# A change to a kernel

A Trainium2 kernel in raw Bass. Each change is traced through the code before it is run; then its result is given, and at the end why.

## The inputs

The reference program's inputs, by name, type and shape:

~~~text
x: float32 [8, 256, 512]
ctx_2048: float32 [8, 256, 512]
L0_xattn_Wh: float32 [4, 128, 128]
L0_xattn_wg_w: float32 [512, 512]
L0_xattn_wo_w: float32 [512, 512]
L0_xattn_gn_gamma: float32 [512]
L0_xattn_gn_beta: float32 [512]
L0_ffn_w1: float32 [1408, 512]
L0_ffn_w2: float32 [512, 1408]
L0_ffn_w3: float32 [1408, 512]
L1_xattn_Wi: float32 [1536, 16]
L1_xattn_bi: float32 [16]
L1_xattn_Wf: float32 [1536, 16]
L1_xattn_bf: float32 [16]
L1_xattn_ln_scale: float32 [512]
L1_ffn_norm_w: float32 [512]
L1_ffn_gate_w: float32 [32, 512]
L1_ffn_w13: float32 [32, 512, 512]
L1_ffn_w2: float32 [32, 256, 512]
L1_ffn_shared_gate_w: float32 [512, 256]
L1_ffn_shared_up_w: float32 [512, 256]
L1_ffn_shared_down_w: float32 [256, 512]
~~~

## The kernel

This version passes the check below. Parts that the changes do not touch are left out, as marked.

~~~python
from contextlib import ExitStack, contextmanager
import numpy as np
import concourse.bass as bass
from concourse import mybir
ALU = mybir.AluOpType
ACT = mybir.ActivationFunctionType
AX = mybir.AxisListType
F32 = mybir.dt.float32
F32R = mybir.dt.float32r
BF16 = mybir.dt.bfloat16
I32 = mybir.dt.int32
U32 = mybir.dt.uint32
ds = bass.ds
P = 128
B, S, D = 8, 256, 512
KD = D // P
CB = S // P
T = B * S
NT = T // P
# ... lines 20 to 33 left out
NE, TOPK, FI = 32, 4, 256
# ... lines 35 to 39 left out
class Steps:
    def __init__(self, eng, sem):
        self.eng, self.sem, self.n, self.base = eng, sem, 0, 0
    def did(self, ins):
        ins.then_inc(self.sem, 1)
        self.n += 1
    def settle(self):
        self.eng.wait_ge(self.sem, self.base + self.n)
# ... lines 48 to 51 left out
    def loop(self, lo, hi, per):
        before = self.n
# ... lines 54 to 58 left out
def shape_constants():
# ... lines 60 to 65 left out
    first = dect[:P].reshape(P, H0 * S)
# ... lines 67 to 69 left out
    ident = np.eye(P, dtype=np.float32)
    future = np.where(r[:, None] <= r[None, :], 0.0, MASKED).astype(np.float32)
    before = (r[:, None] < r[None, :]).astype(np.float32)
# ... lines 73 to 78 left out
def program(nc, a, out, upto=99):
    with ExitStack() as top:
        held = [ExitStack(), []]
        def sem(name):
            held[1].append(held[0].enter_context(nc.semaphore(name)))
            return held[1][-1]
# ... lines 85 to 97 left out
        def psum(st, name, shape, dt=F32):
            return st.enter_context(nc.psum_tensor(name, shape, dt))
        def sbuf(st, name, shape, dt=F32):
            return st.enter_context(nc.sbuf_tensor(name, shape, dt))
        x = sbuf(top, "x_res", [P, NT, D])
        ident = sbuf(top, "ident", [P, P])
        powers = sbuf(top, "powers", [P, 2])
        x_rows = a["x"].rearrange("b (c p) d -> p (b c) d", p=P)
        y_d = [scratch_dram(f"y_d{s}", [T + P + NE, D]) for s in range(2)]
        ctx_rows = a["ctx_2048"].rearrange("b (c p) d -> p (b c) d", p=P)
        with ExitStack() as st:
# ... lines 109 to 111 left out
            with ExitStack() as sr:
                retention(nc, sr, sem, sbuf, psum, a, x, x_rows, ctx_rows, ident, powers, tern, w_mean, raw, upto)
            if upto >= 2:
                bit_ffn(nc, st, sem, sbuf, psum, x, ident, powers, tern, w_mean)
        clear_semaphores()
        if upto >= 3:
            with ExitStack() as st:
                mlstm(nc, st, sem, sbuf, psum, scratch_dram, a, x, ctx_rows, ident, powers, upto)
        if upto >= 4:
            with ExitStack() as st:
                experts(nc, st, sem, sbuf, psum, scratch_dram, y_d, a, x, ident, powers, out)
# ... lines 123 to 130 left out
class Norm:
# ... lines 132 to 149 left out
    def power(self, pool, powers, n, lanes):
        pool.wait_ge(self.var_ready, n)
        self.nc.gpsimd.tensor_tensor(self.rstd[:, 0:lanes], self.ve[:, 0:lanes],
                                     powers[:, 0:1].to_broadcast([P, lanes]), ALU.pow).then_inc(self.rstd_ready, 1)
def retention(nc, st, sem, sbuf, psum, a, x, x_rows, ctx_rows, ident, powers, tern, w_mean, raw, upto):
# ... lines 155 to 165 left out
    def load_raw(eng, j, dst):
        src = a[f"L0_ffn_{names[j]}"].rearrange("(j p) d -> p j d", p=P)
        eng.dma_start(dst[:].rearrange("p (j d) -> p j d", j=src.shape[1]), src).then_inc(raw_in[j], 16)
# ... lines 169 to 171 left out
    def mean(pool, steps, j):
# ... lines 173 to 176 left out
        nc.gpsimd.tensor_tensor(wrec[:, j:j + 1], m, powers[:, 1:2], ALU.pow).then_inc(mean_ready, 1)
# ... lines 178 to 187 left out
    with ExitStack() as sa:
# ... lines 189 to 212 left out
        def _(sp):
            sp.dma_start(x[:, 0:CB, :], x_rows[:, 0:CB, :]).then_inc(x_in[0], 16)
            sp.dma_start(ident[:], a["consts"][:, C_ID:C_ID + P]).then_inc(ident_in, 16)
# ... lines 216 to 230 left out
        def _(pool):
            steps = Steps(pool, pool_step)
            nc.gpsimd.memset(zeros[:], 0.0).then_inc(fill_done, 1)
            nc.gpsimd.memset(powers[:, 0:1], -0.5).then_inc(fill_done, 1)
            nc.gpsimd.memset(powers[:, 1:2], -1.0).then_inc(fill_done, 1)
# ... lines 236 to 306 left out
        def _(pe):
# ... lines 308 to 321 left out
            def turn(dst, src, done):
                for k in range(KD):
                    last = nc.tensor.transpose(dst[:, k * P:(k + 1) * P], src[:, k * P:(k + 1) * P], ident[:])
                last.then_inc(done, 1)
# ... lines 326 to 371 left out
    with ExitStack() as sb_:
# ... lines 373 to 444 left out
        def _(act):
# ... lines 446 to 454 left out
            def rest(lo, hi):
                with act.Fori(lo, hi) as b:
                    act.wait_ge(p_ps, 2 * b)
                    batch(b)
# ... lines 459 to 496 left out
def bit_ffn(nc, st, sem, sbuf, psum, x, ident, powers, tern, w_mean):
# ... lines 498 to 548 left out
    def after(eng, semaphore, value):
        if not isinstance(value, int) or value > 0:
            eng.wait_ge(semaphore, value)
# ... lines 552 to 587 left out
    def _(pe):
# ... lines 589 to 624 left out
        def tile(t, par):
# ... lines 626 to 629 left out
            more = not isinstance(t, int) or t + 1 < NT
# ... lines 631 to 634 left out
            if not first:
                if more:
# ... lines 637 to 642 left out
        tiles(pe.Fori, tile, tile, tile)
# ... lines 644 to 646 left out
    def _(act):
        for n, (pieces, dst) in enumerate(jobs):
            if n % 2:
                act.wait_ge(wt_ps, n + 1)
                nc.scalar.copy(dst, (tab, tbb)[n % 2][:, 0:len(pieces), :]).then_inc(wt_sb[n % 2], 1)
# ... lines 652 to 663 left out
        def copy_x(t, par):
            act.wait_ge(xqt_ps, t + 1)
            nc.scalar.copy(xqt[:, par], tbb[:, 0:KD, :]).then_inc(xqt_sb, 1)
# ... lines 667 to 672 left out
        def copy_h(t):
            act.wait_ge(hta_ps, t + 1)
            nc.scalar.copy(hqt[:, 0:KA, :], tab[:, 0:KA, :]).then_inc(hta_sb, 1)
            act.wait_ge(htb_ps, t + 1)
            nc.scalar.copy(hqt[:, KA:KF, :], tbb[:, 0:KF - KA, :]).then_inc(htb_sb, 1)
        def tile(t, par):
            inner = not isinstance(t, int)
# ... lines 680 to 696 left out
        tiles(act.Fori, tile, tile, tile)
# ... lines 698 to 700 left out
    def _(dve):
        steps = Steps(dve, dve_step)
        nc.vector.tensor_copy(identb[:], ident[:]).then_inc(idb_ready, 1)
# ... lines 704 to 742 left out
        def tile(t, par):
            inner = not isinstance(t, int)
# ... lines 745 to 768 left out
def mlstm(nc, st, sem, sbuf, psum, scratch_dram, a, x, ctx_rows, ident, powers, upto):
# ... lines 770 to 778 left out
    with ExitStack() as sa:
# ... lines 780 to 786 left out
        ring = [psum(sa, f"m_ring{i}", [P, 512]) for i in range(5)]
# ... lines 788 to 795 left out
        def _(sp):
# ... lines 797 to 815 left out
            with sp.Fori(0, B // 2 - 1) as i:
# ... lines 817 to 825 left out
        def _(pool):
            with pool.Fori(0, B) as b:
                norm.power(pool, powers, b + 1, CB)
        @block.vector
        def _(dve):
# ... lines 831 to 834 left out
            def normalise(b):
                norm.stats(steps, [x[:, ds(CB * b + c, 1), :] for c in range(CB)], LN_EPS)
                dve.wait_ge(norm.rstd_ready, b + 1)
                if not isinstance(b, int) or b:
# ... lines 839 to 842 left out
            def copies(b, u, i):
                if not isinstance(i, int) or i:
# ... lines 845 to 861 left out
        def _(act):
            def batch(b, u, i):
                if not isinstance(i, int) or i:
                    act.wait_ge(stored[u], 64 * i)
                for c in range(CB):
                    act.wait_ge(xt_ps, 2 * b + c + 1)
                    nc.scalar.copy(qt[:, u, :, c * P:(c + 1) * P],
# ... lines 869 to 874 left out
            with act.Fori(1, B // 2) as i:
# ... lines 876 to 878 left out
        def _(pe):
            def batch(b, u, i, first=False):
                for c in range(CB):
# ... lines 882 to 884 left out
                    for k in range(KD):
                        last = nc.tensor.transpose(ring[2 * c][:, k * P:(k + 1) * P], xn[:, c, k * P:(k + 1) * P], ident[:])
# ... lines 887 to 891 left out
                    for k in range(KD):
                        last = nc.tensor.transpose(ring[2 * c + 1][:, k * P:(k + 1) * P], cx[:, u, c, k * P:(k + 1) * P], ident[:])
# ... lines 894 to 906 left out
            with pe.Fori(1, B // 2) as i:
                for u in range(2):
                    batch(2 * i + u, u, i)
    with ExitStack() as sg:
        names = ("ig", "fg", "soft", "cum", "g", "m", "negm", "fl", "zero")
        ig, fg, soft, cum, g, m, negm, fl, zero = (sbuf(sg, "d_" + n, [BH, S]) for n in names)
        tg = psum(sg, "d_tg", [P, 512])
# ... lines 914 to 949 left out
        def _(pe):
            for n, (src, ready) in enumerate(((g, g_ready), (fl, fl_ready))):
                pe.wait_ge(ready, 1)
                for c in range(CB):
                    last = nc.tensor.transpose(tg[:, (2 * n + c) * P:(2 * n + c + 1) * P], src[:, c * P:(c + 1) * P], ident[:])
                last.then_inc(t_ps, 1)
    with ExitStack() as sh:
# ... lines 957 to 973 left out
        qk = psum(sh, "h_qk", [P, HG, 512])
        pvb = [psum(sh, f"h_pv{i}", [P, CB, HG + WIDE - 1, W]) for i in range(2)]
        cst_in = sem("h_cst_in")
        ld = [sem(f"h_ld{u}") for u in range(2)]
        (fills, dve_step, g_staged, v_staged, masked, d_ready, qk_ps, c_ready, pv_ps, h_sb, h_read, hc_in, hc_ready,
         sq_ready, var_ready, rs_ready, pool_step, x_added) = (
            sem("h_" + n) for n in ("fills", "dve_step", "g_staged", "v_staged", "masked", "d_ready", "qk_ps",
# ... lines 981 to 984 left out
        OPEN = 2
        HH = HG // 2
        def after(eng, semaphore, value):
            if not isinstance(value, int) or value > 0:
                eng.wait_ge(semaphore, value)
        def batches(eng, first, middle, last):
            first(0, 0, 0)
            with eng(0, B // 2 - 1) as i:
# ... lines 993 to 996 left out
        def _(sp):
# ... lines 998 to 1012 left out
            with sp.Fori(0, B // 2 - 1) as i:
# ... lines 1014 to 1017 left out
        def _(pool):
            steps = Steps(pool, pool_step)
            nc.gpsimd.memset(va[:], 1.0).then_inc(fills, 1)
# ... lines 1021 to 1025 left out
            def finish(b, u):
# ... lines 1027 to 1033 left out
                nc.gpsimd.tensor_tensor(rs[:].rearrange("p c h -> p (c h)"), var[:].rearrange("p c h -> p (c h)"),
                                        powers[:, 0:1].to_broadcast([P, CB * NH]), ALU.pow).then_inc(rs_ready, 1)
# ... lines 1036 to 1039 left out
            for opened in (hc_ready, rs_ready, x_added):
                pool.sem_inc(opened, OPEN)
# ... lines 1042 to 1046 left out
        def _(act):
            def stage_g(b, m, u):
                act.wait_ge(ld[u], LOADS * m + LOADS)
                after(act, c_ready, 2 * NG * (b - 1))
                nc.scalar.copy(gst[:, u], g_t[:, :, ds(b * NH, NH)]).then_inc(g_staged, 1)
            def stage_v(b, u):
                nc.scalar.copy(va[:, u, :, 0:NH, 0:DH], cx[:, u].rearrange("p c (h e) -> p c h e", e=DH)).then_inc(v_staged, 1)
# ... lines 1054 to 1064 left out
            def take(b, k, u):
# ... lines 1066 to 1068 left out
                nc.scalar.copy(hr[:, u, :, HG * k:HG * (k + 1), :], pvb[k % 2][:, :, 0:HG, :]).then_inc(h_sb, 1)
# ... lines 1070 to 1073 left out
            def batch(b, m, u, first=False, final=False):
                for k in range(NG):
                    if k < NG - 1:
                        decays(b, k + 1, u)
                    elif not final:
# ... lines 1079 to 1086 left out
                if not final:
                    stage_v(b + 1, 1 - u)
            act.wait_ge(fills, 1)
# ... lines 1090 to 1092 left out
            batches(act.Fori, lambda *v: batch(*v, first=True), batch, lambda *v: batch(*v, final=True))
# ... lines 1094 to 1096 left out
        def _(pe):
# ... lines 1098 to 1129 left out
            batches(pe.Fori, lambda *v: batch(*v, first=True), batch, batch)
            values(B - 1, NG - 1, 1)
        @block.vector
        def _(dve):
# ... lines 1134 to 1169 left out
            def batch(b, m, u, first=False, final=False):
                for k in range(NG):
# ... lines 1172 to 1174 left out
                    elif not final:
# ... lines 1176 to 1180 left out
            dve.sem_inc(h_read, OPEN)
            dve.sem_inc(var_ready, OPEN)
            mask(0, 0, 0)
            mask(0, 1, 0)
            batches(lambda lo, hi: steps.loop(lo, hi, 12), lambda *v: batch(*v, first=True), batch,
                    lambda *v: batch(*v, final=True))
            divide(B - 1, 1)
            variance(B - 1)
def experts(nc, st, sem, sbuf, psum, scratch_dram, y_d, a, x, ident, powers, out):
    r_d = scratch_dram("r_d", [T, D + NE + 1])
    logits = sbuf(st, "logits", [P, NT, NE])
# ... lines 1192 to 1200 stand in the diff
    w2_in = [sem(f"w2_in{u}") for u in range(2)]
    def load_w13(eng, e, u):
        eng.dma_start(w13[:, u], a["L1_ffn_w13"][ds(e, 1)].rearrange("e (k p) f -> p (e k) f", p=P)).then_inc(w13_in[u], 16)
    def load_w2(eng, e, u):
        eng.dma_start(w2[:, u], a["L1_ffn_w2"][ds(e, 1)].rearrange("e (k p) f -> p (e k) f", p=P)).then_inc(w2_in[u], 16)
    with ExitStack() as sa:
# ... lines 1207 to 1221 left out
        tbank = [psum(sa, f"e_t{c}", [P, 512]) for c in range(CB)]
        lbank = psum(sa, "e_l", [P, 512])
        gbank = psum(sa, "e_g", [P, KI, S])
        ubank = psum(sa, "e_u", [P, KI, S])
        dbank = [psum(sa, f"e_d{c}", [P, D]) for c in range(CB)]
        norm = Norm(nc, sa, sem, sbuf, "ln3", CB)
        (e_in, w_in, gwt_ps, gwt_sb, dve_step, xl_ready, base_ready, ms_ready, me_ready, rr_ready, r_ready, r_free,
         r_ps, rt_sb, l_ps, l_sb, g_ps, u_ps, sil_ready, av_ready, d_ps, added) = (
            sem("e_" + n) for n in ("in", "w_in", "gwt_ps", "gwt_sb", "dve_step", "xl_ready", "base_ready", "ms_ready",
                                    "me_ready", "rr_ready", "r_ready", "r_free", "r_ps", "rt_sb", "l_ps", "l_sb",
                                    "g_ps", "u_ps", "sil_ready", "av_ready", "d_ps", "added"))
        r_out = [sem(f"e_r_out{u}") for u in range(2)]
        OPEN = 2
        block = sa.enter_context(nc.Block())
        @block.sync
        def _(sp):
# ... lines 1238 to 1246 left out
            sp.sem_inc(r_free, OPEN)
            with sp.Fori(0, B // 2) as i:
                for u in range(2):
                    b = 2 * i + u
                    sp.wait_ge(r_ready, b + 1)
                    sp.dma_start(r_d[ds(S * b, S), 0:D].rearrange("(c p) d -> p c d", p=P), r[:, u]).then_inc(r_out[u], 16)
                    sp.wait_ge(r_out[u], 16 * i + 16)
                    sp.sem_inc(r_free, 1)
        @block.gpsimd
        def _(pool):
            pool.sem_inc(base_ready, OPEN)
            with pool.Fori(0, B) as b:
                norm.power(pool, powers, b + 1, CB)
                pool.wait_ge(me_ready, b + 1)
                nc.gpsimd.tensor_tensor(rr[:], me[:], powers[:, 0:1].to_broadcast([P, CB]), ALU.pow).then_inc(rr_ready, 1)
# ... lines 1262 to 1265 left out
        def _(dve):
            steps = Steps(dve, dve_step)
            dve.sem_inc(av_ready, OPEN)
# ... lines 1269 to 1295 left out
            def residual(b):
# ... lines 1297 to 1301 left out
                last.then_inc(added, 1)
            dve.sem_inc(added, 1)
            dve.sem_inc(l_sb, 1)
# ... lines 1305 to 1317 left out
        def _(act):
            def squares(b):
                act.wait_ge(xl_ready, b + 1)
                for c in range(CB):
                    act.wait_ge(ms_ready, CB * b + c) if not (isinstance(b, int) and b == 0 and c == 0) else None
                    nc.scalar.activation(sq[:], xl[:, c, :], ACT.Square, accum_out=ms[:, c:c + 1]).then_inc(ms_ready, 1)
            def turned(b, u):
                act.wait_ge(r_ps, OPEN + b + 1)
                act.wait_ge(u_ps, OPEN + b - 1)
                for c in range(CB):
                    last = nc.scalar.copy(rt[:, u, :, c * P:(c + 1) * P], tbank[c][:].rearrange("p (k n) -> p k n", n=P))
                last.then_inc(rt_sb, 1)
# ... lines 1330 to 1333 left out
            act.sem_inc(sil_ready, OPEN)
            squares(0)
            turned(0, 0)
            squares(1)
            silu(0)
            turned(1, 1)
            with act.Fori(0, B // 2 - 1) as i:
                for u in range(2):
# ... lines 1342 to 1344 left out
                    turned(b + 1, u)
            silu(B - 1)
        @block.tensor
        def _(pe):
            pe.wait_ge(e_in, 32)
            for k in range(KD):
                last = nc.tensor.transpose(lbank[:, k * NE:(k + 1) * NE], gw[:, k * P:(k + 1) * P], ident[0:NE, 0:NE])
            last.then_inc(gwt_ps, 1)
            for opened in (r_ps, d_ps, u_ps):
                pe.sem_inc(opened, OPEN)
            pe.wait_ge(gwt_sb, 1)
            pe.wait_ge(w_in, 48)
            def turn(b, u):
                pe.wait_ge(r_ready, b + 1)
                for c in range(CB):
                    for k in range(KD):
                        last = nc.tensor.transpose(tbank[c][:, k * P:(k + 1) * P], r[:, u, c, k * P:(k + 1) * P], ident[:])
                last.then_inc(r_ps, 1)
# ... lines 1363 to 1377 left out
            def down(b, u):
                pe.wait_ge(av_ready, OPEN + b + 1)
                pe.wait_ge(added, b + 1)
# ... lines 1381 to 1385 left out
            turn(0, 0)
            up(0, 0)
            turn(1, 1)
            with pe.Fori(0, B // 2 - 1) as i:
                for u in range(2):
                    b = 2 * i + 1 + u
                    up(b, 1 - u)
                    turn(b + 1, u)
# ... lines 1394 to 1397 left out
    with ExitStack() as sr:
# ... lines 1399 to 1404 left out
        ef = sbuf(sr, "rt_ef", [P, NT, TOPK])
        ex = sbuf(sr, "rt_ex", [P, NT, NE])
        es = sbuf(sr, "rt_es", [P, NT])
        oh = sbuf(sr, "rt_oh", [P, TOPK, NT, NE])
# ... lines 1409 to 1412 left out
        prod = sbuf(sr, "rt_prod", [P, TOPK, NT, NE])
        pk = sbuf(sr, "rt_pk", [P, NT, TOPK])
        pi = sbuf(sr, "rt_pi", [P, NT, TOPK], I32)
        li = sbuf(sr, "rt_li", [P, NT, TOPK], I32)
        bi = sbuf(sr, "rt_bi", [P, NT, TOPK], I32)
        lo = sbuf(sr, "rt_lo", [P, NT * TOPK])
        hi = sbuf(sr, "rt_hi", [P, NT * TOPK])
        ohlo = sbuf(sr, "rt_ohlo", [P, 2, TOPK, P])
        ohhi = sbuf(sr, "rt_ohhi", [P, 2, TOPK, P])
        rank_bank = psum(sr, "rt_rank", [P, 512])
        cnt_bank = psum(sr, "rt_cnt", [P, 512])
# ... lines 1424 to 1430 stand in the diff
        ends = sbuf(sr, "rt_ends", [P, NE])
        past = sbuf(sr, "rt_past", [P, NE])
# ... lines 1433 to 1435 left out
        first = sbuf(sr, "rt_first", [P, 1])
# ... lines 1437 to 1440 left out
        lost = sbuf(sr, "rt_lost", [P, NT, NE])
# ... lines 1442 to 1451 left out
        empty = sbuf(sr, "rt_empty", [P, P])
        bef, iota, tok = cst[:, 0:P], cst[:, P:2 * P], cst[:, 2 * P:2 * P + NT]
# ... lines 1454 to 1460 stand in the diff
        @block.sync
        def _(sp):
            sp.dma_start(cst[:], a["consts"][:, C_BEF:C_ALL]).then_inc(cst_in, 16)
            sp.dma_start(y_d[0][0:T, :].rearrange("(c p) d -> p c d", p=P), x[:]).then_inc(base_out, 16)
            sp.wait_ge(fills, 3)
            sp.dma_start(y_d[1][0:T, :].rearrange("(p q) d -> p q d", p=P),
                         zero_row[:].unsqueeze(1).to_broadcast([P, NT, D])).then_inc(base_out, 16)
            sp.wait_ge(w_ready, 1)
            sp.dma_start(r_d[:, D:].rearrange("(t p) e -> p t e", p=P), weights[:]).then_inc(base_out, 16)
            for s in range(2):
                sp.dma_start(y_d[s][T + P:, :], zero_row[0:NE, :]).then_inc(base_out, 16)
            sp.wait_ge(base_out, 80)
        @block.gpsimd
        def _(pool):
            nc.gpsimd.memset(onesb[:], 1.0).then_inc(fills, 1)
            nc.gpsimd.memset(zerob[:], 0.0).then_inc(fills, 1)
            nc.gpsimd.memset(zero_row[:], 0.0).then_inc(fills, 1)
        @block.scalar
# ... lines 1479 to 1487 stand in the diff
            pe.wait_ge(fills, 2)
            nc.tensor.matmul(tab[:], zerob[:], zerob[:], start=True, stop=False, skip_group_check=True)
# ... lines 1490 to 1493 left out
            for n in range(4):
                last = nc.tensor.matmul(tile_bank[:, n], utile_w[:, n], ident[:], start=True, stop=True)
# ... lines 1496 to 1506 stand in the diff
                    for k in range(TOPK):
                        last = nc.tensor.matmul(tab[:], ohlo[:, u, k, :], ohhi[:, u, k, :], start=False, stop=False,
# ... lines 1509 to 1511 left out
            nc.tensor.transpose(turn_bank[:], token_of[:], ident[:]).then_inc(turn_ps, 1)
# ... lines 1513 to 1516 left out
        def _(dve):
# ... lines 1518 to 1528 left out
            steps.then(nc.vector.tensor_copy(ef[:], i8[:, :, 0:TOPK]))
            for k in range(TOPK):
# ... lines 1531 to 1544 left out
            dve.sem_inc(w_ready, 1)
# ... lines 1546 to 1553 left out
            steps.then(nc.vector.tensor_scalar(tiles_i[:], tiles_i[:], P.bit_length() - 1, None, ALU.arith_shift_right))
            steps.then(nc.vector.tensor_copy(tiles[:], tiles_i[:]))
            steps.then(nc.vector.tensor_tensor(tiles[:], tiles[:], over[:], ALU.add))
            steps.did(nc.vector.tensor_scalar(unit[:], tok[:, 0:1], float(T), None, ALU.add))
            steps.then(nc.vector.tensor_tensor_scan(ends[:], tiles[:], offs[:, 0, :], 0.0, ALU.add, ALU.add))
            steps.did(nc.vector.tensor_scalar(utile[:], ends[:, NE - 1:NE], -1.0, None, ALU.add))
            steps.did(nc.vector.tensor_tensor(starts[:], ends[:], tiles[:], ALU.subtract))
            steps.then(nc.vector.tensor_scalar(past[:], ends[:], unit[:], None, ALU.is_le))
# ... lines 1562 to 1568 stand in the diff
            steps.did(nc.vector.tensor_scalar(late[:], utile[:], float(RT), None, ALU.is_ge))
            steps.did(nc.vector.tensor_scalar(spare[:], first[:], float(P), None, ALU.add))
            steps.then(nc.vector.tensor_scalar(wcol[:], first[:], -1.0, float(NE), ALU.mult, ALU.add))
# ... lines 1572 to 1581 left out
            dve.sem_inc(mask_ready, 1)
# ... lines 1583 to 1587 left out
            steps.then(nc.vector.tensor_tensor(lost[:], offs[:], weights[:, :, 0:NE], ALU.mult))
            nc.vector.scalar_tensor_tensor(lost[:], lost[:], float(2 ** -20), mask[:], ALU.mult, ALU.mult).then_inc(lost_ready, 1)
            for k in range(TOPK):
                steps.did(nc.vector.tensor_tensor(prod[:, k], oh[:, k], pos[:], ALU.mult))
            steps.settle()
            for k in range(TOPK):
# ... lines 1594 to 1598 left out
            steps.then(nc.vector.tensor_scalar(bi[:], pi[:], P.bit_length() - 1, None, ALU.arith_shift_right))
            steps.did(nc.vector.tensor_copy(lo[:], flat(li)))
            steps.then(nc.vector.tensor_copy(hi[:], flat(bi)))
            with dve.Fori(0, NT // 2) as i:
                for u in range(2):
                    t = 2 * i + u
                    dve.wait_ge(hot_used, t + 1)
                    for k in range(TOPK):
                        c = ds(TOPK * t + k, 1)
# ... lines 1608 to 1614 left out
            steps.did(nc.vector.tensor_scalar(final_row[:], tile_bank[:, 2, :], lead[:], float(T), ALU.mult, ALU.add))
# ... lines 1616 to 1624 left out
            steps.did(nc.vector.tensor_copy(route[:, 0], token_of[:]))
            dve.wait_ge(same_ps, 1)
            steps.then(nc.vector.tensor_copy(route[:, 1], same_bank[:]))
    with ExitStack() as se:
# ... lines 1629 to 1649 stand in the diff
                                    "xt_hi", "xt_lo", "h_ps", "gs_ready", "av_ready", "at_ps", "at_hi", "at_lo",
                                    "eo_ps", "eo_sb"))
# ... lines 1652 to 1703 stand in the diff
                sp.wait_ge(w13_in[u], 16 * i + 16)
                sp.wait_ge(w2_in[u], 16 * i + 16)
                sp.sem_inc(w_ready, 1)
            with sp.Fori(0, NE // 2 - 1) as i:
# ... lines 1708 to 1712 left out
                    sp.wait_ge(w2_lo, e + 1)
                    load_w2(sp, e + 2, u)
            for u in range(2):
# ... lines 1716 to 1725 stand in the diff
                hi, lo = xt[s]
                pe.wait_ge(w13_lo, e + 1)
# ... lines 1728 to 1733 left out
            def turn_act(i, s):
                pe.wait_ge(av_ready, OPEN + 2 * i + s + 1)
                for f in range(KI):
                    last = nc.tensor.transpose(abank[s][:, f * P:(f + 1) * P], av[s][:, f * P:(f + 1) * P], ident[:])
                last.then_inc(at_ps, 1)
            def down(i, s, e, between=None):
# ... lines 1740 to 1743 left out
                pe.wait_ge(eo_sb, OPEN + 2 * i + s - 1)
                for f in range(KI):
                    nc.tensor.matmul(obank[s][:], hi[:, f, :], w2p[0][:, at, f, :], start=f == 0, stop=False)
                    nc.tensor.matmul(obank[s][:], hi[:, f, :], w2p[1][:, at, f, :], start=False, stop=False)
# ... lines 1748 to 1750 left out
                for f in range(KI):
                    last = nc.tensor.matmul(obank[s][:], lo[:, f, :], w2p[0][:, at, f, :], start=False, stop=f == KI - 1)
# ... lines 1753 to 1767 stand in the diff
                    for s in range(2):
                        up(i + 1, s, following[s])
            n = last_of(pe)
            first = experts_of(0)
# ... lines 1772 to 1787 stand in the diff
                act.wait_ge(av_ready, OPEN + 2 * i + s - 1)
                nc.scalar.activation(gs[s][:], hbank[s][:, 0:FI], ACT.Silu).then_inc(gs_ready, 1)
            def turned_act(i, s):
                act.wait_ge(at_ps, OPEN + 2 * i + s + 1)
# ... lines 1792 to 1815 stand in the diff
                return nc.vector.tensor_tensor(dst, src, hi.bitcast(F32), ALU.subtract)
            def turned(i, s):
                dve.wait_ge(xt_hi, 2 * i + s + 1)
                lo_part(xt[s][1][:], xbank[s][:].rearrange("p (k n) -> p k n", n=P), xt[s][0][:]).then_inc(xt_lo, 1)
# ... lines 1820 to 1828 left out
            def at_first_unit(j, code):
                with dve.If(code < (NE - 2) * STRIDE):
                    with dve.If(code % STRIDE == 0):
                        dve.wait_ge(eo_ps, OPEN + j)
                        split(code // STRIDE + 2)
            def gated(i, s):
                dve.wait_ge(gs_ready, 2 * i + s + 1)
                dve.wait_ge(at_ps, OPEN + 2 * i + s - 1)
                nc.vector.scalar_tensor_tensor(av[s][:], gs[s][:], rw[:, s:s + 1], hbank[s][:, FI:2 * FI],
                                               ALU.mult, ALU.mult).then_inc(av_ready, 1)
# ... lines 1839 to 1865 stand in the diff
            sem("c_" + n) for n in ("final_in", "final_ready", "lost_ps", "paired", "summed", "stored"))
        block = sc.enter_context(nc.Block())
        def rows(dram, c):
# ... lines 1869 to 1875 stand in the diff
                sp.wait_ge(summed, c + 1)
                sp.dma_start(rows(out.rearrange("b s d -> (b s) d"), c),
                             parts[:, 0, c * R:(c + 1) * R, :]).then_inc(stored, 16)
# ... lines 1879 to 1885 stand in the diff
        def _(pe):
            pe.wait_ge(final_ready, 1)
            for c in range(CH):
# ... lines 1889 to 1900 stand in the diff
                dve.wait_ge(part_in[c], 32)
                nc.vector.tensor_tensor(mine, mine, other, ALU.add).then_inc(paired, 1)
                dve.wait_ge(paired, c + 1)
                dve.wait_ge(lost_ps, c + 1)
                nc.vector.tensor_tensor(mine, mine, lost_y[c % 2][:], ALU.add).then_inc(summed, 1)
# ... lines 1906 to 1921 left out
~~~

## The check

Each version is built for the chip and then run in the instruction-level simulator with its race detector on. The run must end, and the outputs must be finite and agree with the reference within bounds. A version can fail by a data race, a semaphore race, a deadlock, NaN or inf, wrong values, a read of memory that it has not written, or a refusal by the build. The simulator fills memory that was never written with NaN and refuses most reads of bytes that still belong to an earlier tile. The race detector takes semaphore waits and drains, with what follows from them, as order. Queue order serves between TensorE's matmuls and transposes, except in the row-tile case below; on another engine it does not order a compute instruction's write after an earlier compute instruction's read, whatever the distance. It also counts as data races, when nothing orders them, two engines on one PSUM bank and 32-partition quadrant, reads included; two matmuls from different row tiles of one tiling mode into one bank and quadrant; and two Pool instructions in which different Q7 cores both read or both write the same 16 partitions, the cores being counted from each operand's start partition. A wait on an engine's compute instruction covers its earlier compute instructions. Most reads of SBUF or PSUM bytes last written under another tensor's name are refused, padding included.

## Change 1, to the kernel above

~~~diff
--- before.py
+++ after.py
@@ -1192,9 +1192,8 @@
     route = sbuf(st, "route", [P, 2, ROUTES], I32)
     unit_tile = sbuf(st, "unit_tile", [P, ROUTES], I32)
     unit_col = sbuf(st, "unit_col", [P, ROUTES], I32)
-    lost_t = sbuf(st, "lost_t", [NE, T])
+    lost_t = sbuf(st, "lost_t", [P, NT // 4, P])
     last_round = sbuf(st, "last_round", [P, 1], I32)
-    carry = sbuf(st, "carry", [P, 2])
     w13 = sbuf(st, "w13", [P, 2, KD, 2 * FI])
     w2 = sbuf(st, "w2", [P, 2, KI, D])
     w13_in = [sem(f"w13_in{u}") for u in range(2)]
@@ -1424,7 +1423,7 @@
         tab = psum(sr, "rt_tab", [P, P])
         turn_bank = psum(sr, "rt_turn", [P, P])
         tile_bank = psum(sr, "rt_tile", [P, 4, P])
-        lost_bank = [psum(sr, f"rt_lost{h}", [NE, 4 * P]) for h in range(2)]
+        lost_bank = psum(sr, "rt_lost_bank", [P, NT // 4, P])
         same_bank = psum(sr, "rt_same", [P, P])
         tiles = sbuf(sr, "rt_tiles", [P, NE])
         tiles_i = sbuf(sr, "rt_tiles_i", [P, NE], I32)
@@ -1454,7 +1453,7 @@
         cst_in, dve_step, step2, ex_in, ex_ready, mask_ready, ranked, hot_ready, hot_used, tile_ps = (
             sem("rt_" + n) for n in ("cst_in", "dve_step", "step2", "ex_in", "ex_ready", "mask_ready", "ranked",
                                      "hot_ready", "hot_used", "tile_ps"))
-        lost_ready, lost_ps, lost_sb = (sem("rt_" + n) for n in ("lost_ready", "lost_ps", "lost_sb"))
+        lost_ready, lost_ps = (sem("rt_" + n) for n in ("lost_ready", "lost_ps"))
         fills, base_out, w_ready, turn_ps, token_ready, turned_ready, same_ps = (
             sem("rt_" + n) for n in ("fills", "base_out", "w_ready", "turn_ps", "token_ready", "turned_ready", "same_ps"))
         block = sr.enter_context(nc.Block())
@@ -1479,9 +1478,8 @@
         def _(act):
             act.wait_ge(ex_in, 1)
             nc.scalar.activation(ex[:], ex[:], ACT.Exp).then_inc(ex_ready, 1)
-            for h in range(NT // 4):
-                act.wait_ge(lost_ps, h + 1)
-                nc.scalar.copy(lost_t[:, 4 * h * P:4 * (h + 1) * P], lost_bank[h % 2][:]).then_inc(lost_sb, 1)
+            act.wait_ge(lost_ps, 1)
+            nc.scalar.copy(lost_t[:], lost_bank[:])
         @block.tensor
         def _(pe):
             pe.sem_inc(hot_used, 2)
@@ -1496,11 +1494,8 @@
             last.then_inc(tile_ps, 1)
             pe.wait_ge(lost_ready, 1)
             for h in range(NT // 4):
-                if h >= 2:
-                    pe.wait_ge(lost_sb, h - 1)
-                for t in range(4):
-                    last = nc.tensor.transpose(lost_bank[h % 2][:, t * P:(t + 1) * P], lost[:, 4 * h + t, :], ident[:])
-                last.then_inc(lost_ps, 1)
+                last = nc.tensor.transpose(lost_bank[:, h, :], lost[:, 4 * h:4 * h + 4, :].rearrange("p t e -> p (t e)"), ident[:])
+            last.then_inc(lost_ps, 1)
             with pe.Fori(0, NT // 2) as i:
                 for u in range(2):
                     pe.wait_ge(hot_ready, 2 * i + u + 1)
@@ -1562,7 +1557,7 @@
             steps.did(nc.vector.tensor_copy(last_round[:], utile[:]))
             steps.did(nc.vector.tensor_reduce(first[:], past[:], AX.X, ALU.add))
             steps.then(nc.vector.tensor_tensor(tiles[:], past[:], tiles[:], ALU.mult))
-            steps.did(nc.vector.tensor_scalar(last_round[:], last_round[:], 1, None, ALU.arith_shift_right))
+            steps.did(nc.vector.tensor_scalar(last_round[:], last_round[:], 2, None, ALU.arith_shift_right))
             steps.then(nc.vector.tensor_reduce(utile[:], tiles[:], AX.X, ALU.add))
             steps.did(nc.vector.tensor_scalar(lead[:], unit[:], 0.0, None, ALU.is_equal))
             steps.then(nc.vector.tensor_tensor(utile[:], unit[:], utile[:], ALU.subtract))
@@ -1629,21 +1624,22 @@
         SPLIT = 3
         w13p = [sbuf(se, f"x_w13_{p}", [P, SPLIT, KD, 2 * FI], F32R) for p in ("hi", "lo")]
         w2p = [sbuf(se, f"x_w2_{p}", [P, SPLIT, KI, D], F32R) for p in ("hi", "lo")]
-        ix = sbuf(se, "x_ix", [P, 2], I32)
-        ox = [sbuf(se, f"x_ox{s}", [P, 1], I32) for s in range(2)]
-        xg = [sbuf(se, f"x_g{s}", [P, D + NE + 1]) for s in range(2)]
+        ix = [sbuf(se, f"x_ix{q}", [P, 2], I32) for q in range(2)]
+        ox = [sbuf(se, f"x_ox{q}", [P, 2], I32) for q in range(2)]
+        xg = [[sbuf(se, f"x_g{q}{s}", [P, D + NE + 1]) for s in range(2)] for q in range(2)]
         rw = sbuf(se, "x_rw", [P, 2])
         xt = [[sbuf(se, f"x_t{s}_{p}", [P, KD, P], F32R) for p in ("hi", "lo")] for s in range(2)]
         gs = [sbuf(se, f"x_gs{s}", [P, FI]) for s in range(2)]
         av = [sbuf(se, f"x_av{s}", [P, FI]) for s in range(2)]
         avt = [[sbuf(se, f"x_avt{s}_{p}", [P, KI, P], F32R) for p in ("hi", "lo")] for s in range(2)]
-        eo = [sbuf(se, f"x_eo{s}", [P, D]) for s in range(2)]
+        eo = [[sbuf(se, f"x_eo{q}{s}", [P, D]) for s in range(2)] for q in range(2)]
         xbank = [psum(se, f"x_xb{s}", [P, D]) for s in range(2)]
         hbank = [psum(se, f"x_h{s}", [P, 2 * FI]) for s in range(2)]
         abank = [psum(se, f"x_ab{s}", [P, FI]) for s in range(2)]
         obank = [psum(se, f"x_o{s}", [P, D]) for s in range(2)]
-        got = [sem(f"x_got{s}") for s in range(2)]
+        got = [[sem(f"x_got{q}{s}") for s in range(2)] for q in range(2)]
         added = [sem(f"x_added{s}") for s in range(2)]
+        ticks = sem("x_ticks")
         (fills, ix_ready, ox_ready, rw_ready, w_ready, w13_hi, w13_lo, w2_hi, w2_lo, xt_ps, xt_hi, xt_lo, h_ps, gs_ready, av_ready,
          at_ps, at_hi, at_lo, eo_ps, eo_sb) = (
             sem("x_" + n) for n in ("fills", "ix_ready", "ox_ready", "rw_ready", "w_ready", "w13_hi", "w13_lo", "w2_hi", "w2_lo", "xt_ps",
@@ -1652,52 +1648,54 @@
         OPEN = 2
         block = se.enter_context(nc.Block())
         def last_of(eng):
-            return eng.value_load(last_round[0:1, 0:1], min_val=0, max_val=(T * TOPK // P + NE) // 2 - 1)
+            return eng.value_load(last_round[0:1, 0:1], min_val=0, max_val=(T * TOPK // P + NE) // 4 - 1)
         def code_of(eng, j):
             return eng.value_load(unit_tile[0:1, ds(j, 1)], min_val=0, max_val=NE * STRIDE - 1)
         def column_of(eng, j):
             return eng.value_load(unit_col[0:1, ds(j, 1)], min_val=0, max_val=NE)
         @block.gpsimd
         def _(pool):
-            for s in range(2):
-                nc.gpsimd.memset(xg[s][:], 0.0).then_inc(fills, 1)
-            pool.wait_ge(fills, 2)
-            def gathers(i, first=False):
-                if not first:
-                    pool.wait_ge(rw_ready, 2 * i)
-                nc.gpsimd.tensor_copy(ix[:], route[:, 1, ds(2 * i, 2)]).then_inc(ix_ready, 1)
-                pool.wait_ge(ix_ready, i + 1)
-                nc.gpsimd.tensor_tensor(carry[:, 0:1], powers[:, 0:1], powers[:, 0:1], ALU.mult)
+            for q in range(2):
+                for s in range(2):
+                    nc.gpsimd.memset(xg[q][s][:], 0.0).then_inc(fills, 1)
+            pool.wait_ge(fills, 4)
+            def gathers(r, q):
+                pool.wait_ge(ix_ready, r + 1)
+                if not isinstance(r, int) or r >= 2:
+                    pool.wait_ge(rw_ready, 2 * r - 2)
+                pool.sem_inc(ticks, 1)
                 for s in range(2):
                     nc.gpsimd.indirect_dma_start(
-                        out=xg[s][:], out_offset=None, in_=r_d,
-                        in_offset=bass.IndirectOffsetOnAxis(ap=ix[:, s:s + 1], axis=0),
-                        bounds_check=T - 1, oob_is_err=False).then_inc(got[s], 16)
-            def scatter(i, s, first=False):
-                if not first:
-                    pool.wait_ge(added[s], 16 * i)
-                j = 2 * i + s
-                nc.gpsimd.tensor_copy(ox[s][:], route[:, 0, ds(j, 1)]).then_inc(ox_ready, 1)
-                pool.wait_ge(ox_ready, j + 1)
-                pool.wait_ge(eo_sb, OPEN + j + 1)
-                nc.gpsimd.tensor_tensor(carry[:, s:s + 1], powers[:, 0:1], powers[:, 0:1], ALU.mult)
+                        out=xg[q][s][:], out_offset=None, in_=r_d,
+                        in_offset=bass.IndirectOffsetOnAxis(ap=ix[q][:, s:s + 1], axis=0),
+                        bounds_check=T - 1, oob_is_err=False).then_inc(got[q][s], 16)
+            def scatter(r, q, s):
+                if s == 0:
+                    pool.wait_ge(ox_ready, r + 1)
+                if not isinstance(r, int) or r:
+                    pool.wait_ge(added[s], 16 * r)
+                pool.wait_ge(eo_sb, OPEN + 2 * r + s + 1)
+                pool.sem_inc(ticks, 1)
                 nc.gpsimd.indirect_dma_start(
-                    out=y_d[s], out_offset=bass.IndirectOffsetOnAxis(ap=ox[s][:], axis=0),
-                    in_=eo[s][:], in_offset=None, bounds_check=T + P + NE - 1, compute_op=ALU.add).then_inc(added[s], 16)
-            gathers(0, first=True)
+                    out=y_d[s], out_offset=bass.IndirectOffsetOnAxis(ap=ox[q][:, s:s + 1], axis=0),
+                    in_=eo[q][s][:], in_offset=None, bounds_check=T + P + NE - 1, compute_op=ALU.add).then_inc(added[s], 16)
+            def round_of(r, q, more=True):
+                if more:
+                    gathers(r + 2, q)
+                scatter(r, q, 0)
+                scatter(r, q, 1)
             n = last_of(pool)
-            gathers(1)
-            gathers(2)
-            scatter(0, 0, first=True)
-            scatter(0, 1, first=True)
+            gathers(0, 0)
+            gathers(1, 1)
+            round_of(0, 0)
+            round_of(1, 1)
             with pool.Fori(1, n) as i:
-                gathers(i + 2)
-                scatter(i, 0)
-                scatter(i, 1)
-            scatter(n, 0)
-            scatter(n, 1)
+                round_of(2 * i, 0)
+                round_of(2 * i + 1, 1)
+            round_of(2 * n, 0)
+            round_of(2 * n + 1, 1, more=False)
             for s in range(2):
-                pool.wait_ge(added[s], 16 * n + 16)
+                pool.wait_ge(added[s], 32 * n + 32)
         @block.sync
         def _(sp):
             def arrived(i, u):
@@ -1716,10 +1714,10 @@
                 arrived(NE // 2 - 1, u)
         @block.tensor
         def _(pe):
-            def turn(i, s):
-                pe.wait_ge(got[s], 16 * i + 16)
+            def turn(n, q, s):
+                pe.wait_ge(got[q][s], 16 * n + 16)
                 for k in range(KD):
-                    last = nc.tensor.transpose(xbank[s][:, k * P:(k + 1) * P], xg[s][:, k * P:(k + 1) * P], ident[:])
+                    last = nc.tensor.transpose(xbank[s][:, k * P:(k + 1) * P], xg[q][s][:, k * P:(k + 1) * P], ident[:])
                 last.then_inc(xt_ps, 1)
             def up(i, s, e):
                 at = ds(e % SPLIT, 1)
@@ -1753,15 +1751,17 @@
                 last.then_inc(eo_ps, 1)
             for opened in (xt_ps, at_ps, eo_ps):
                 pe.sem_inc(opened, OPEN)
-            pe.wait_ge(fills, 2)
-            turn(0, 0)
-            turn(0, 1)
+            pe.wait_ge(fills, 4)
+            turn(0, 0, 0)
+            turn(0, 0, 1)
             def experts_of(i):
                 return [code_of(pe, 2 * i + s) // STRIDE for s in range(2)]
-            def rest(i, e, following=None):
+            def rest(n, q, e, following=None):
+                i = 2 * n + q
                 turn_act(i, 0)
-                turn(i + 1, 0)
-                turn(i + 1, 1)
+                if following:
+                    turn(n + q, 1 - q, 0)
+                    turn(n + q, 1 - q, 1)
                 down(i, 0, e[0], between=lambda: turn_act(i, 1))
                 down(i, 1, e[1])
                 if following:
@@ -1772,16 +1772,18 @@
             for s in range(2):
                 up(0, s, first[s])
             with pe.Fori(0, n) as i:
-                rest(i, experts_of(i), experts_of(i + 1))
-            rest(n, experts_of(n))
+                for q in range(2):
+                    rest(i, q, experts_of(2 * i + q), experts_of(2 * i + q + 1))
+            rest(n, 0, experts_of(2 * n), experts_of(2 * n + 1))
+            rest(n, 1, experts_of(2 * n + 1))
         @block.scalar
         def _(act):
-            def turned(i, s, first=False):
+            def turned(i, q, s, first=False):
                 j = 2 * i + s
                 act.wait_ge(xt_ps, OPEN + j + 1)
                 if not first:
                     act.wait_ge(av_ready, OPEN + j - 1)
-                nc.scalar.copy(rw[:, s:s + 1], xg[s][:, ds(D + column_of(act, j), 1)]).then_inc(rw_ready, 1)
+                nc.scalar.copy(rw[:, s:s + 1], xg[q][s][:, ds(D + column_of(act, j), 1)]).then_inc(rw_ready, 1)
                 nc.scalar.copy(xt[s][0][:], xbank[s][:].rearrange("p (k n) -> p k n", n=P)).then_inc(xt_hi, 1)
             def silu(i, s):
                 act.wait_ge(h_ps, 2 * i + s + 1)
@@ -1792,24 +1794,31 @@
                 act.wait_ge(eo_ps, OPEN + 2 * i + s - 1)
                 nc.scalar.copy(avt[s][0][:], abank[s][:].rearrange("p (f n) -> p f n", n=P)).then_inc(at_hi, 1)
             act.sem_inc(eo_sb, OPEN)
-            turned(0, 0, first=True)
-            turned(0, 1, first=True)
-            def round_of(i, first=False):
+            turned(0, 0, 0, first=True)
+            turned(0, 0, 1, first=True)
+            def round_of(i, q, more=True, before=None):
                 silu(i, 0)
                 silu(i, 1)
                 turned_act(i, 0)
-                turned(i + 1, 0)
-                turned(i + 1, 1)
+                if more:
+                    turned(i + 1, 1 - q, 0)
+                    turned(i + 1, 1 - q, 1)
                 turned_act(i, 1)
                 for s in range(2):
                     act.wait_ge(eo_ps, OPEN + 2 * i + s + 1)
-                    if not first:
-                        act.wait_ge(added[s], 16 * i)
-                    nc.scalar.copy(eo[s][:], obank[s][:]).then_inc(eo_sb, 1)
+                    if before is not None:
+                        act.wait_ge(added[s], 16 * before)
+                    nc.scalar.copy(eo[q][s][:], obank[s][:]).then_inc(eo_sb, 1)
             n = last_of(act)
-            round_of(0, first=True)
-            with act.Fori(1, n + 1) as i:
-                round_of(i)
+            round_of(0, 0)
+            round_of(1, 1)
+            with act.Fori(0, n - 1) as i:
+                round_of(2 * i + 2, 0, before=2 * i + 1)
+                round_of(2 * i + 3, 1, before=2 * i + 2)
+            for s in range(2):
+                act.wait_ge(added[s], 32 * n)
+            round_of(2 * n, 0)
+            round_of(2 * n + 1, 1, more=False)
         @block.vector
         def _(dve):
             def lo_part(dst, src, hi):
@@ -1839,27 +1848,51 @@
             def turned_act(i, s):
                 dve.wait_ge(at_hi, 2 * i + s + 1)
                 lo_part(avt[s][1][:], abank[s][:].rearrange("p (f n) -> p f n", n=P), avt[s][0][:]).then_inc(at_lo, 1)
+            def gather_rows(r, q):
+                nc.vector.tensor_copy(ix[q][:], route[:, 1, ds(2 * r, 2)]).then_inc(ix_ready, 1)
+            def scatter_rows(r, q, before):
+                if before is not None:
+                    for s in range(2):
+                        dve.wait_ge(added[s], 16 * before)
+                nc.vector.tensor_copy(ox[q][:], route[:, 0, ds(2 * r, 2)]).then_inc(ox_ready, 1)
+            def round_of(r, q, more=True, before=None):
+                codes_next = [code_of(dve, 2 * r + 1), code_of(dve, 2 * r + 2)]
+                if more:
+                    gather_rows(r + 2, q)
+                gated(r, 0)
+                turned_act(r, 0)
+                gated(r, 1)
+                if more:
+                    turned(r + 1, 0)
+                turned_act(r, 1)
+                if more:
+                    turned(r + 1, 1)
+                scatter_rows(r, q, before)
+                for s in range(2 if more else 0):
+                    at_first_unit(2 * r + 1 + s, codes_next[s])
+            gather_rows(0, 0)
+            gather_rows(1, 1)
             dve.sem_inc(av_ready, OPEN)
             split(0)
             turned(0, 0)
             turned(0, 1)
             split(1)
             at_first_unit(0, code_of(dve, 0))
-            with dve.Fori(0, last_of(dve) + 1) as i:
-                codes_next = [code_of(dve, 2 * i + 1), code_of(dve, 2 * i + 2)]
-                gated(i, 0)
-                turned_act(i, 0)
-                gated(i, 1)
-                turned(i + 1, 0)
-                turned_act(i, 1)
-                turned(i + 1, 1)
-                for s in range(2):
-                    at_first_unit(2 * i + 1 + s, codes_next[s])
+            n = last_of(dve)
+            round_of(0, 0)
+            round_of(1, 1)
+            with dve.Fori(0, n - 1) as i:
+                round_of(2 * i + 2, 0, before=2 * i + 1)
+                round_of(2 * i + 3, 1, before=2 * i + 2)
+            for s in range(2):
+                dve.wait_ge(added[s], 32 * n)
+            round_of(2 * n, 0)
+            round_of(2 * n + 1, 1, more=False)
     with ExitStack() as sc:
         CH = 4
         R = NT // CH
         parts = sbuf(sc, "c_parts", [P, 2, NT, D])
-        final = sbuf(sc, "c_final", [NE, 2, D])
+        final = sbuf(sc, "c_final", [P, 2, D])
         lost_y = [psum(sc, f"c_lost{h}", [P, R, D]) for h in range(2)]
         part_in = [sem(f"c_part_in{c}") for c in range(CH)]
         final_in, final_ready, lost_ps, paired, summed, stored = (
@@ -1869,7 +1902,8 @@
             return dram[0:T, :].rearrange("(t p) d -> p t d", p=P)[:, c * R:(c + 1) * R, :]
         @block.sync
         def _(sp):
-            sp.dma_start(final[:, 0], y_d[0][T + P:, :]).then_inc(final_in, 16)
+            for g in range(R):
+                sp.dma_start(final[g * NE:(g + 1) * NE, 0], y_d[0][T + P:, :]).then_inc(final_in, 16)
             for c in range(CH):
                 sp.dma_start(parts[:, 0, c * R:(c + 1) * R, :], rows(y_d[0], c)).then_inc(part_in[c], 16)
             for c in range(CH):
@@ -1879,7 +1913,8 @@
             sp.wait_ge(stored, 16 * CH)
         @block.scalar
         def _(act):
-            act.dma_start(final[:, 1], y_d[1][T + P:, :]).then_inc(final_in, 16)
+            for g in range(R):
+                act.dma_start(final[g * NE:(g + 1) * NE, 1], y_d[1][T + P:, :]).then_inc(final_in, 16)
             for c in range(CH):
                 act.dma_start(parts[:, 1, c * R:(c + 1) * R, :], rows(y_d[1], c)).then_inc(part_in[c], 16)
         @block.tensor
@@ -1889,12 +1924,12 @@
                 if c >= 2:
                     pe.wait_ge(summed, c - 1)
                 for t in range(R):
-                    last = nc.tensor.matmul(lost_y[c % 2][:, t, :], lost_t[:, (c * R + t) * P:(c * R + t + 1) * P],
-                                            final[:, 0, :], start=True, stop=True)
+                    last = nc.tensor.matmul(lost_y[c % 2][:, t, :], lost_t[t * NE:(t + 1) * NE, c, :],
+                                            final[t * NE:(t + 1) * NE, 0, :], start=True, stop=True)
                 last.then_inc(lost_ps, 1)
         @block.vector
         def _(dve):
-            dve.wait_ge(final_in, 32)
+            dve.wait_ge(final_in, 32 * R)
             nc.vector.tensor_tensor(final[:, 0], final[:, 0], final[:, 1], ALU.add).then_inc(final_ready, 1)
             for c in range(CH):
                 mine, other = (parts[:, h, c * R:(c + 1) * R, :] for h in range(2))
~~~

### Trace

1. Hunks in order.
- `lost_t` becomes [P, 4, P]; `carry` goes.
- Two `rt_lost` banks become one `rt_lost_bank` [P, 4, P]; `lost_sb` goes.
- The ScalarE copy becomes one; 16 transposes become 4.
- `last_round` shifts by 2 instead of 1.
- In `se`, `ix`, `ox`, `xg`, `eo` and `got` gain a parity q; `ticks` is new.
- `last_of` max becomes //4 - 1.
- Pool: memsets, gathers and scatters are rewritten. PE: `turn` and `rest`. ScalarE: `turned` and `round_of`. VectorE: `gather_rows`, `scatter_rows` and an unrolled loop.
- `sc`: `final` is on 128 partitions, loaded four times from each of two queues; the matmuls use row tiles.

2. Shapes of the lost path. T = 2048, NT = 16, NT // 4 = 4, R = 4. `lost[:, 4*h:4*h+4, :]` flattens to 128 columns (t e), so the transpose puts t*32+e on partitions and tokens on columns. Later `lost_t[t*NE:(t+1)*NE, c, :]` is token tile 4c+t, which the old code took at `(c*R+t)*P`. The bank holds 4*128*4 = 2048 bytes, exactly one bank. The four transposes accumulate nothing.

3. Removed waits there. `pe.wait_ge(lost_sb, h - 1)` protected reused banks; each h now has its own columns. ScalarE reads only after `lost_ps` 1, incremented by the fourth transpose, and no later lost transpose enters that bank. The copy carries no increment, and its reader is two blocks later. No wait in `sc` named the last old copies either; the block boundaries supply this order.

4. Row tiles in `sc`. Could matmuls at rows 0, 32, 64 and 96 meet in one bank? `lost_y[c % 2][:, t, :]` is 512 fp32 = 2 KiB per t, so every row tile has its own bank. The two tensors take 8 banks. Chunk c+2 returns to the same bank with the same row tile, after `pe.wait_ge(summed, c - 1)`. Both operands start on partition 32t with K = 32; the Trainium skill's TensorE page allows the four start rows 0/32/64/96. MATMULs complete in program order, so the increment on t = 3 covers the others.

5. `final`: 4 loads per half on two queues give 8*16 = 128 = `32 * R`. All 128 partitions of both halves are written before the add, and PE waits for `final_ready`.

6. Round count. There are at least 32 units, one for each expert, and at most 96. U = last unit is within 31..95, so n = U >> 2 is within 7..23, and rounds 0..2n+1 cover units 0..4n+3, at most 95. Up to three units past U may run. Their codes come from lines partly left out; the old code could also run one such unit and loaded codes beyond it by the same formula. The loops have n >= 7, so no empty-loop case arises.

7. Pool gathers. `gathers(0,0)`, `(1,1)`, then 2, 3; the loop reaches 2n and 2n+1; `round_of(2n, 0)` adds 2n+2. VectorE supplies `ix_ready` 2n+3 in its own round 2n. `rw_ready` for r is 2r-2: ScalarE has read the weights of rounds 0..r-2, each after `xt_ps`, so PE has also finished with `xg[q]` of round r-2. At r = 2n+2 the wait is 4n+2, met by `turned` of round 2n.

8. Is `ix[q]` overwritten while a gather reads it? VectorE writes it for r+2 at round r, having run `turned(r, 0)` and `turned(r, 1)`. Those wait for `xt_hi`, which follows `xt_ps`, which follows `pe.wait_ge(got[q][s], 16*n+16)`. Both gathers of round r are therefore complete.

9. PE indices. In `rest` with q = 0, `turn(n, 1, s)` is round 2n+1, the (n+1)th on `got[1]`: 16n+16. With q = 1, `turn(n+1, 0, s)` is round 2n+2 there: 16n+32. The last `rest(n, 1, ...)` has no following and turns nothing. In-flight gathers on one `got` cannot mix, since r+2 starts after r was consumed.

10. Gather 2n+2 therefore has no consumer. Pool's final waits name `added`, and the skill's DMA page says completion is not ordered by queue. Could it race with `sc`? In `se`, `w13p` is 2*3*4*512*4 = 49152 bytes and `w2p` 24576, so `ix` and `xg` start at 73728 or above. In `sc`, `parts` is 65536 and `final` 4096, ending at 69632. With scopes stacked from the same base, neither touches `xg`, `ix` or their bytes. It reads `r_d`, which no printed later line writes. No wait names its `got` count. Whether the left-out final lines clear semaphores cannot be seen; this is a residual risk.

11. Scatters. Round r waits for `ox_ready` r+1, `added[s]` 16r and `eo_sb` OPEN+2r+s+1, so the accumulates into `y_d[s]` stay serial. `ox[q]` and `eo[q]` are rewritten at round r after `added` 16(r-1), meaning scatters 0..r-2 finished. r = 2: `before=1`, 16. A middle trip i = 5, r = 12: `before=11`, 176. The tail waits 32n, covering rounds up to 2n-1. Rounds 0 and 1 use fresh buffers.

12. Does the tail wait of 32n deadlock? Scatter 2n-1 needs `ox_ready` 2n, issued at the end of VectorE round 2n-1; `eo_sb` from ScalarE round 2n-1; and before it Pool's gather 2n+1, needing `ix_ready` 2n+2 and `rw_ready` 4n. All of these precede the tail waits. PE `down(2n-1)` needs `at_lo` and splits already issued. The chain drains.

13. The last VectorE round skips `at_first_unit` of 4n+3. That unit is at or past U, hence not the first unit of an expert that still needs a split two ahead; U's expert already has its weights unless hidden counting is unusual.

14. Removing `carry` leaves each wait before `pool.sem_inc(ticks, 1)` and the DMA on the same sequencer, so the DMA is issued after them. `fills` reaches 4 from four memsets, matching both waits, so `xg` rows skipped by bounds hold zero or finite old rows.

15. Space: `se` grows by 4360 + 4096 bytes while `lost_t` saves 6144; the listed tensors sum to about 170 KiB against roughly 208. PSUM in `sr` falls to 7 banks. Semaphores grow by two net. VectorE, PE and ScalarE load more values per loop body; register limits are not stated.

16. Weighing: no certain fault appears. The riskiest new access is the unconsumed gather 2n+2 into `xg[0]`; the offset sum in step 10 keeps it clear of `parts` and `final`. The parity reuse is closed by `pool.wait_ge(rw_ready, 2 * r - 2)`. The forecast is a pass, with a data race from the stray gather as the main alternative.

Verdict before the run: it passes the check (chance of passing: 73 in 100).

### Result

The version passed the check. It also gave the right result on a Trainium2 chip.

## Why change 1 passed

A near version failed with a semaphore race:

~~~text
SemaphoreRace: PE (I-5829) waits for semaphore $158 x_got0 >= 16, which can be met by Pool (I-5557) (incremented it to 16) and also by Pool (I-5565) (incremented it to 32): on hardware the wait may pass after either.
~~~

From that version to this one:

~~~diff
--- before.py
+++ after.py
@@ -1638,5 +1638,5 @@
         abank = [psum(se, f"x_ab{s}", [P, FI]) for s in range(2)]
         obank = [psum(se, f"x_o{s}", [P, D]) for s in range(2)]
-        got = [sem(f"x_got{s}") for s in range(2)]
+        got = [[sem(f"x_got{q}{s}") for s in range(2)] for q in range(2)]
         added = [sem(f"x_added{s}") for s in range(2)]
         ticks = sem("x_ticks")
@@ -1669,5 +1669,5 @@
                         out=xg[q][s][:], out_offset=None, in_=r_d,
                         in_offset=bass.IndirectOffsetOnAxis(ap=ix[q][:, s:s + 1], axis=0),
-                        bounds_check=T - 1, oob_is_err=False).then_inc(got[s], 16)
+                        bounds_check=T - 1, oob_is_err=False).then_inc(got[q][s], 16)
             def scatter(r, q, s):
                 if s == 0:
@@ -1715,6 +1715,6 @@
         @block.tensor
         def _(pe):
-            def turn(i, q, s):
-                pe.wait_ge(got[s], 16 * i + 16)
+            def turn(n, q, s):
+                pe.wait_ge(got[q][s], 16 * n + 16)
                 for k in range(KD):
                     last = nc.tensor.transpose(xbank[s][:, k * P:(k + 1) * P], xg[q][s][:, k * P:(k + 1) * P], ident[:])
@@ -1757,9 +1757,10 @@
             def experts_of(i):
                 return [code_of(pe, 2 * i + s) // STRIDE for s in range(2)]
-            def rest(i, q, e, following=None):
+            def rest(n, q, e, following=None):
+                i = 2 * n + q
                 turn_act(i, 0)
                 if following:
-                    turn(i + 1, 1 - q, 0)
-                    turn(i + 1, 1 - q, 1)
+                    turn(n + q, 1 - q, 0)
+                    turn(n + q, 1 - q, 1)
                 down(i, 0, e[0], between=lambda: turn_act(i, 1))
                 down(i, 1, e[1])
@@ -1773,7 +1774,7 @@
             with pe.Fori(0, n) as i:
                 for q in range(2):
-                    rest(2 * i + q, q, experts_of(2 * i + q), experts_of(2 * i + q + 1))
-            rest(2 * n, 0, experts_of(2 * n), experts_of(2 * n + 1))
-            rest(2 * n + 1, 1, experts_of(2 * n + 1))
+                    rest(i, q, experts_of(2 * i + q), experts_of(2 * i + q + 1))
+            rest(n, 0, experts_of(2 * n), experts_of(2 * n + 1))
+            rest(n, 1, experts_of(2 * n + 1))
         @block.scalar
         def _(act):
~~~

The easiest break is the completion count of the gathers. Pool issues `gathers(0, 0)` and `gathers(1, 1)` with nothing between them that waits for the first to land. In the near version both raised `got[s]`. The message shows PE's wait for `x_got0 >= 16` reachable by two Pool instructions, reaching 16 and 32; only the s = 0 gathers raise `got[0]`, so these are its first two, those of rounds 0 and 1.

The rule comes from the message, and the Trainium skill's DMA page agrees: with two DMAs in flight on one semaphore, increments of the later one can fill the earlier one's count.

Here `.then_inc(got[q][s], 16)` gives each parity its own semaphore, and PE counts per parity with `pe.wait_ge(got[q][s], 16 * n + 16)`. The next gather on the same semaphore is round r + 2. It waits for `rw_ready` 2(r+2) - 2 = 2r + 2, so ScalarE has copied both weights of round r. Each copy follows `xt_ps`, which follows PE's wait on `got`. Only one gather per semaphore is thus outstanding at any wait. The indices agree: after q = 0, `turn(n, 1, s)` takes round 2n+1; after q = 1, `turn(n + 1, 0, s)` takes 2n+2.

The trace in hindsight. The forecast was right. Steps 7 to 9 decided it: `rw_ready` at 2r-2, the index order, and "r+2 starts after r was consumed". The near version had the same `rw_ready` wait; what it lacked was a semaphore per parity, so that r+2, and not r+1, is the next gather on the count. Step 16 ranked the unconsumed gather 2n+2 above this semaphore. The pass settles, for the checker, the stray gather of step 10, the skipped splits of step 13, and the space and register doubts of step 15; the chip run also gave the right result. Step 10 guessed that scopes stack from one base and left the semaphore clearing open. Steps 6 and 13 rested partly on left-out lines for codes beyond the last unit.

To carry over. When a change double-buffers DMA destinations so that two transfers are in flight together, check that each in-flight buffer has its own completion semaphore, unless every wait counts all the transfers in flight, and that its next transfer is ordered after the wait on the previous one or after the previous one's own completion increments.
